# A change to a kernel

A Trainium2 kernel in raw Bass. Each change is traced through the code before it is run; then its result is given, and at the end why.

## The inputs

From the reference program:

~~~python
kernel_name = 'mk_recurrent_d1_jaxref_r4_507147'
_drawn_inputs = setup_inputs
def setup_inputs(seed: int=0):
    np.random.seed(seed)
    _w = jnp.asarray
    def _L0_attn_setup():
        import jax, jax.numpy as jnp
        import numpy as np
        import math
        NUM_RFS = 256
        DIM = 256
        OUT_DIM = 256
        B, S = (4, 512)
        def _rfs(xw, ab, AB, gs):
            dot_products = jnp.einsum('...d,rd->...r', xw, ab[:, None] * gs)
            correction = (0.5 * jnp.sum(xw * xw, axis=-1))[..., None] * (ab * ab)
            return 1.0 / math.sqrt(NUM_RFS) * AB * jnp.exp(dot_products - correction)
        key = jax.random.key(seed)
        k1, k2, k3, k4 = jax.random.split(key, 4)
        x = jax.random.normal(k1, (B, S, DIM), dtype=jnp.float32) * 0.03
        input_weights = jax.random.normal(k2, (OUT_DIM, DIM), dtype=jnp.float32) * 0.03
        xis = jax.random.uniform(k3, (NUM_RFS,), dtype=jnp.float32) * 0.5
        proj_matrix = jax.random.normal(k4, (NUM_RFS, DIM), dtype=jnp.float32)
        return {'x': x, 'input_weights': input_weights, 'xis': xis, 'proj_matrix': proj_matrix}
    _L0_attn_in = _L0_attn_setup()
    def _L0_ffn_setup():
        import jax, jax.numpy as jnp
        import numpy as np
        D_IN, D_HID = (256, 1024)
        def _ternary(key, shape):
            return jax.random.randint(key, shape, -1, 2).astype(jnp.float32)
        def _tlin(x, w, s):
            return jnp.einsum('bsi,oi->bso', x, w) * s
        key = jax.random.key(seed)
        ks = jax.random.split(key, 12)
        inv = lambda fan: 1.0 / np.sqrt(fan).astype(np.float32)
        return {'x': jax.random.normal(ks[0], (4, 512, D_IN), dtype=jnp.float32), 'w1_w': _ternary(ks[1], (D_HID, D_IN)), 'w1_s': jax.random.uniform(ks[2], (D_HID,), dtype=jnp.float32) * inv(D_IN), 'w2_w': _ternary(ks[3], (D_HID, D_IN)), 'w2_s': jax.random.uniform(ks[4], (D_HID,), dtype=jnp.float32) * inv(D_IN), 'h1_w': _ternary(ks[5], (D_HID, D_HID)), 'h1_s': jax.random.uniform(ks[6], (D_HID,), dtype=jnp.float32) * inv(D_HID), 'h2_w': _ternary(ks[7], (D_HID, D_HID)), 'h2_s': jax.random.uniform(ks[8], (D_HID,), dtype=jnp.float32) * inv(D_HID), 'w3_w': _ternary(ks[9], (D_IN, D_HID)), 'w3_s': jax.random.uniform(ks[10], (D_IN,), dtype=jnp.float32) * inv(D_HID)}
    _L0_ffn_in = _L0_ffn_setup()
    _d = {'L0_attn_x': _L0_attn_in['x'], 'L0_attn_input_weights': _L0_attn_in['input_weights'], 'L0_attn_xis': _L0_attn_in['xis'], 'L0_attn_proj_matrix': _L0_attn_in['proj_matrix'], 'L0_ffn_w1_w': _L0_ffn_in['w1_w'], 'L0_ffn_w1_s': _L0_ffn_in['w1_s'], 'L0_ffn_w2_w': _L0_ffn_in['w2_w'], 'L0_ffn_w2_s': _L0_ffn_in['w2_s'], 'L0_ffn_h1_w': _L0_ffn_in['h1_w'], 'L0_ffn_h1_s': _L0_ffn_in['h1_s'], 'L0_ffn_h2_w': _L0_ffn_in['h2_w'], 'L0_ffn_h2_s': _L0_ffn_in['h2_s'], 'L0_ffn_w3_w': _L0_ffn_in['w3_w'], 'L0_ffn_w3_s': _L0_ffn_in['w3_s']}
    _x0 = _d['L0_attn_x']
    _d['L0_attn_x'] = jax.random.normal(jax.random.fold_in(jax.random.key(seed), 1), (8, 1024, 256), dtype=_x0.dtype)
    del _x0
    return _d
def setup_inputs(seed=0):
    import zlib
    import numpy as np
    out = dict(_drawn_inputs(seed))
    spreads = {}
    factors = {}
    for name, (base, spread) in spreads.items():
        noise = np.random.default_rng([zlib.crc32(name.encode()), seed]).standard_normal(out[name].shape)
        drawn = base * np.exp(spread * noise) if base else spread * noise
        out[name] = jnp.asarray(drawn.astype(out[name].dtype))
    for name, factor in factors.items():
        out[name] = (out[name] * factor).astype(out[name].dtype)
    return out
~~~

## The kernel

This version passes the check below.

~~~python
from contextlib import ExitStack
import concourse.bass as bass
from concourse import mybir
P = 128
D = 256
H = 1024
R = 256
T = 512
NB = T // P
KD = D // P
KH = H // P
Q = KH // 2
RSQRT_SEED = float(0x5F3759DF)
ALU = mybir.AluOpType
ACT = mybir.ActivationFunctionType
F32 = mybir.dt.float32
F32R = mybir.dt.float32r
I32 = mybir.dt.int32
PIECES = ["A11", "A21", "A12", "A22", "S2", "S3", "S4", "S1"]
RING = 8
FLAG_TILE = 7
COUNT = 256
WEIGHTS = 2 * D * H + 2 * H * H + H * D
FAST = [("A11", "b11"), ("A12", "b21"), ("S2", "t2"), ("S1", "t1"), ("S3", "t3"), ("S4", "b22"), ("A22", "t4")]
FAST_ADDS = [False, False, True, False, True, True, True]
SUMS = {"t1": ("b12", "b11"), "t2": ("b22", "t1"), "t3": ("b22", "b12"), "t4": ("b21", "t2")}
class Lane:
    def __init__(self, sem):
        self.sem, self.count, self.todo, self.passed = sem, 0, [], {}
        self.always = self.todo
    def wait(self, *tokens):
        for sem, value in tokens:
            if self.passed.get(id(sem), 0) < value:
                self.passed[id(sem)] = value
                self.todo.append(lambda e, s=sem, v=value: e.wait_ge(s, v))
    def run(self, make):
        self.todo.append(make)
    def mark(self, make):
        self.count += 1
        self.todo.append(lambda e: make(e).then_inc(self.sem, 1))
        return self.sem, self.count
    def part(self):
        self.todo = []
    def play(self, engine, flag, ready):
        for make in self.always:
            make(engine)
        engine.wait_ge(*ready)
        value = engine.value_load(flag)
        with engine.If(value > 0):
            for make in self.todo:
                make(engine)
class Port:
    def __init__(self, sem):
        self.sem, self.count = sem, 0
    def send(self, lane, dst, src):
        self.count += 16
        lane.todo.append(lambda e: e.dma_start(dst, src).then_inc(self.sem, 16))
        return self.sem, self.count
    @property
    def token(self):
        return self.sem, self.count
def build(nc, x, win, proj, cols_in, w3s_in, wT, out):
    NH = x.shape[0] // T
    NT = NH // 2
    with ExitStack() as ctx:
        def sb(name, shape, dt=F32):
            return ctx.enter_context(nc.sbuf_tensor(name, shape, dt))
        def sem(name):
            return ctx.enter_context(nc.semaphore(name))
        w3s = sb("w3s", [P, 2, D])
        cols = sb("cols", [P, 34])
        ident = sb("ident", [P, P])
        ones = sb("ones", [P, 1])
        good = sb("good", [P, COUNT])
        seen = [sb(f"seen{i}", [P, COUNT]) for i in range(2)]
        cube = sb("cube", [P, COUNT])
        odd = sb("odd", [P, 2])
        flags = sb("flags", [1, 1], I32)
        st = sb("st", [P, 2 * NB, 6])
        mv = sb("mv", [P, 2 * NB, 2])
        sm = sb("sm", [P, 4, 2 * NB])
        ssw = sb("ssw", [P, KD])
        ab2 = sb("ab2", [P, KD])
        amp = sb("amp", [P, 3, KD])
        with ExitStack() as first:
            def sf(name, shape, dt=F32):
                return first.enter_context(nc.sbuf_tensor(name, shape, dt))
            w1 = sf("w1", [P, KD, H], F32R)
            w2 = sf("w2", [P, KD, H], F32R)
            w3 = sf("w3", [P, KH, D], F32R)
            PT = sf("PT", [P, 2, KD, R], F32R)
            WS = sf("WS", [P, 2, KD, D], F32R)
            ring = [sf(f"ring{i}", [P, T], F32R) for i in range(RING)]
            quad = [sf(f"quad{i}", [P, Q, T]) for i in range(7)]
            split = [sf(f"split{i}", [P, Q, 2, T], F32R) for i in range(2)]
            F = sf("F", [P, 2 * KD, 2, T], F32R)
            xT = [sf(f"xT{j}", [P, KD, 2, T], F32R) for j in range(2)]
            xin = [sf(f"xin{j}", [P, NB, D]) for j in range(2)]
            s2 = sf("s2", [P, 2, NB, D])
            ry = sf("ry", [P, 2, NB, D])
            qrow = [sf(f"qrow{j}", [P, T]) for j in range(2)]
            stage = [sf(f"stage{i}", [P, T]) for i in range(2)]
        gw1 = sb("gw1", [P, KD, H])
        gw2 = sb("gw2", [P, KD, H])
        gh = [sb(f"gh{i}", [P, KH, H]) for i in range(2)]
        gw3 = sb("gw3", [P, KH, D])
        gxT = sb("gxT", [P, KD, T])
        gact = [sb(f"gact{i}", [P, KH, T]) for i in range(2)]
        gstage = sb("gstage", [P, T])
        gxin, gres, gs, gy = (sb(n, [P, NB, D]) for n in ("gxin", "gres", "gs", "gy"))
        ps = ctx.enter_context(nc.psum_tensor("ps", [P, 8, T], F32))
        hs = [nc.dram_tensor(f"hs{layer}", [Q, P, len(PIECES), T], F32).ap() for layer in range(2)]
        w3d = nc.dram_tensor("w3d", [P, KH * D], F32).ap()
        s_h = nc.dram_tensor("s_h", [NH, P, NB, D], F32).ap()
        s = [s2[:, j, :, :] for j in range(2)]
        res, yt = ry[:, 0, :, :], ry[:, 1, :, :]
        pe, act, dve, pool = (Lane(sem(n)) for n in ("s_pe", "s_act", "s_dve", "s_pool"))
        sp = Lane(None)
        def port(name):
            return Port(sem(name))
        d_x = [port(f"d_x{j}") for j in range(2)]
        d_res, d_cols, d_pj, d_wi, d_w3s, d_w3 = (port(n) for n in ("d_res", "d_cols", "d_pj", "d_wi", "d_w3s", "d_w3"))
        d_w12 = [port(f"d_w12{i}") for i in range(4)]
        d_ring = [port(f"d_ring{i}") for i in range(RING)]
        d_w3d = port("d_w3d")
        d_land = [port(f"d_land{i}") for i in range(5)]
        copied = {(layer, j): port(f"copied{layer}{j}") for layer in range(2) for j in range(2)}
        stored = [port(f"stored{i}") for i in range(5)]
        d_out = port("d_out")
        d_s = [port(f"d_s{j}") for j in range(2)]
        d_seen = [port(f"d_seen{i}") for i in range(2)]
        x_h = x.rearrange("(h p b) d -> h p b d", p=P, b=NB)
        o_h = out.rearrange("(h p b) d -> h p b d", p=P, b=NB)
        def scale_col(layer, m):
            return cols[:, 8 * layer + m:8 * layer + m + 1]
        xis = cols[:, 32:34]
        free = [[] for _ in range(8)]
        def cast(dst, src, *tokens, func=ACT.Identity, scale=1.0):
            act.wait(*tokens)
            return act.mark(lambda e: e.activation(dst, src, func, scale=scale))
        def vv(dst, a, b, op, *tokens):
            dve.wait(*tokens)
            return dve.mark(lambda e: e.tensor_tensor(dst, a, b, op))
        def vs(dst, a, s1, s2, op0, op1, *tokens):
            dve.wait(*tokens)
            if op1 is None:
                return dve.mark(lambda e: e.tensor_scalar(dst, a, s1, None, op0))
            return dve.mark(lambda e: e.tensor_scalar(dst, a, s1, s2, op0, op1))
        def vst(dst, a, scalar, b, op0, op1, *tokens):
            dve.wait(*tokens)
            return dve.mark(lambda e: e.scalar_tensor_tensor(out=dst, in0=a, scalar=scalar, in1=b, op0=op0, op1=op1))
        def vcopy(dst, src, *tokens):
            dve.wait(*tokens)
            return dve.mark(lambda e: e.tensor_copy(dst, src))
        def mm(dst, stat, mov, start, stop, loose=False):
            pe.run(lambda e: e.matmul(dst, stat, mov, start=start, stop=stop, skip_group_check=loose))
        def mm_mark(dst, stat, mov, start, stop, loose=False):
            return pe.mark(lambda e: e.matmul(dst, stat, mov, start=start, stop=stop, skip_group_check=loose))
        def group(dst, terms, first=True, last=True, loose=False):
            for n, (stat, mov) in enumerate(terms[:-1]):
                mm(dst, stat, mov, first and n == 0, False, loose)
            stat, mov = terms[-1]
            return mm_mark(dst, stat, mov, first and len(terms) == 1, last, loose)
        def turn(dst, src, blk, n=NB):
            for b in range(n):
                def one(e, b=b):
                    return e.transpose(dst[:, b * P:(b + 1) * P], src[:, b, blk * P:(blk + 1) * P], ident[:, :])
                if b + 1 < n:
                    pe.run(one)
            return pe.mark(one)
        xin_free = [[], []]
        xn_done, norm_done, xT_hi, xT_lo, qrow_done, xT_free = {}, {}, {}, {}, {}, {}
        qrow_free = [[], []]
        stage_free = [[], []]
        at_stage = [0]
        def load_x(h):
            sp.wait(*xin_free[h % 2])
            return d_x[h % 2].send(sp, xin[h % 2][:, :, :], x_h[h])
        def stats_tasks(halves):
            n0, n1 = 4 * (halves[0] % 2), 4 * (halves[-1] % 2) + 4
            var, y, u, q = (sm[:, i, n0:n1] for i in range(4))
            box = {}
            def means(h, b):
                i = 4 * (h % 2) + b
                if b == 0:
                    dve.wait(d_x[h % 2].token)
                dve.run(lambda e: e.bn_stats(st[:, i, :], xin[h % 2][:, b, :]))
                box["st"] = dve.mark(lambda e: e.bn_stats(st[:, i + 1, :], xin[h % 2][:, b + 1, :]))
            def aggregate():
                dve.wait(box["st"])
                for i in range(n0, n1):
                    box["mv"] = dve.mark(lambda e, i=i: e.bn_aggr(mv[:, i, :], st[:, i, :]))
            def seed():
                a = vs(var, mv[:, n0:n1, 1], 1e-5, None, ALU.add, None, box["mv"])
                a = vs(y.bitcast(I32), var.bitcast(I32), 1, None, ALU.logical_shift_right, None, a)
                box["y"] = vs(y.bitcast(I32), y.bitcast(I32), -1.0, RSQRT_SEED, ALU.mult, ALU.add, a)
            def newton():
                a = vst(u, y, -0.5, y, ALU.mult, ALU.mult, box["y"])
                a = vv(u, u, var, ALU.mult, a)
                box["y"] = vst(y, u, 1.5, y, ALU.add, ALU.mult, a)
            def normalise(h, b):
                j = h % 2
                for c in (b, b + 1):
                    xn_done[h] = vs(xin[j][:, c, :], xin[j][:, c, :], mv[:, 4 * j + c, 0:1], sm[:, 1, 4 * j + c:4 * j + c + 1],
                                    ALU.subtract, ALU.mult, box["y"])
            def norms():
                a = vv(q, mv[:, n0:n1, 1], y, ALU.mult, box["y"])
                box["q"] = vst(q, q, -0.5 * D, y, ALU.mult, ALU.mult, a)
            out = [lambda h=h, b=b: means(h, b) for h in halves for b in (0, 2)]
            out += [aggregate, seed, newton, newton, newton]
            out += [lambda h=h, b=b: normalise(h, b) for h in halves for b in (0, 2)]
            out += [norms]
            for h in halves:
                norm_done[h] = lambda: box["q"]
            return out
        def turn_rows(h, banks):
            j = h % 2
            for kd in range(KD):
                pe.wait(xn_done[h], *free[banks[kd]])
                tok = turn(ps[:, banks[kd], :], xin[j], kd)
                hi = cast(xT[j][:, kd, 0, :], ps[:, banks[kd], :], tok, *xT_free.get(h - 2, []))
                xT_lo[h] = vv(xT[j][:, kd, 1, :], ps[:, banks[kd], :], xT[j][:, kd, 0, :].bitcast(F32), ALU.subtract, hi)
                free[banks[kd]] = [xT_lo[h]]
            xin_free[j] = [tok]
        def turn_norms(h, bank):
            j = h % 2
            pe.wait(norm_done[h](), *free[bank])
            for b in range(NB):
                i = 4 * j + b
                tok = mm_mark(ps[:, bank, b * P:(b + 1) * P], sm[:, 3, i:i + 1].to_broadcast([P, P]), ident[:, :], True, True)
            qrow_done[h] = cast(qrow[j][:, :], ps[:, bank, :], tok, *qrow_free[j])
            free[bank] = [qrow_done[h]]
        w_round = {}
        def w12_ready(m):
            return [w_round[n, m // Q] for n in range(2)]
        def gated_step(h, m, pair, dst, *tokens):
            j = h % 2
            pe.wait(xT_lo[h], *w12_ready(m), *free[pair[0]])
            a = group(ps[:, pair[0], :], [(w1[:, k, m * P:(m + 1) * P], xT[j][:, k, g, :]) for k in range(KD) for g in range(2)])
            pe.wait(*free[pair[1]])
            b = group(ps[:, pair[1], :], [(w2[:, k, m * P:(m + 1) * P], xT[j][:, k, g, :]) for k in range(KD) for g in range(2)])
            i = at_stage[0] % 2
            at_stage[0] += 1
            silu = cast(stage[i][:, :], ps[:, pair[0], :], a, *stage_free[i], func=ACT.Silu, scale=scale_col(0, m))
            free[pair[0]] = [silu]
            done = vst(dst, ps[:, pair[1], :], scale_col(1, m), stage[i][:, :], ALU.mult, ALU.mult, b, silu, *tokens)
            free[pair[1]] = [done]
            stage_free[i] = [done]
            return done
        def dots(h, banks):
            j = h % 2
            for r in range(KD):
                pe.wait(xT_lo[h], *free[banks[r]])
                tok = group(ps[:, banks[r], :], [(PT[:, wh, kd, r * P:(r + 1) * P], xT[j][:, kd, g, :])
                                                 for kd in range(KD) for wh in range(2) for g in range(2)])
                i = at_stage[0] % 2
                at_stage[0] += 1
                ex = vst(stage[i][:, :], qrow[j][:, :], ab2[:, r:r + 1], ps[:, banks[r], :], ALU.mult, ALU.add,
                         tok, qrow_done[h], *stage_free[i])
                free[banks[r]] = [ex]
                e = cast(stage[i][:, :], stage[i][:, :], ex, func=ACT.Exp)
                f = F[:, KD * j + r, :, :]
                hi = cast(f[:, 0, :], stage[i][:, :], e, *f_free)
                feat[h] = vv(f[:, 1, :], stage[i][:, :], f[:, 0, :].bitcast(F32), ALU.subtract, hi)
                stage_free[i] = [feat[h]]
            qrow_free[j] = [ex]
            xT_free[h] = [tok]
        f_free, feat, mixed = [], {}, {}
        s_free = [[], []]
        yt_free, res_free = [], []
        def mix(h, banks):
            j = h % 2
            pe.wait(feat[h], ws_done[0])
            for b in range(NB):
                bank = banks[b // 2]
                pe.wait(*free[bank])
                tok = group(ps[:, bank, (b % 2) * D:(b % 2 + 1) * D],
                            [(F[:, KD * j + r, g, b * P:(b + 1) * P], WS[:, w, r, :]) for r in range(KD) for g in range(2) for w in range(2)])
                if b % 2:
                    mixed[h] = cast(in_rows(s[j], b // 2), ps[:, bank, :], tok, *s_free[j])
                    free[bank] = [mixed[h]]
            f_free[:] = [tok]
            sp.wait(mixed[h])
            s_stored[j] = d_s[j].send(sp, s_h[h], s[j][:, :, :])
        s_stored = [None, None]
        def in_rows(v, i):
            return v[:, 2 * i:2 * i + 2, :].rearrange("p a b -> p (a b)")
        ws_done = [None]
        pieces = [(layer, name, k) for _ in range(NT) for layer in range(2) for name, _ in FAST for k in range(Q)]
        fed = [0]
        ring_free = [[] for _ in range(RING)]
        piece_stored = {}
        w_kpm = {n: w.rearrange("(k p) m -> p k m", p=P) for n, w in wT.items()}
        def feed():
            n = fed[0]
            if n == len(pieces):
                return
            fed[0] += 1
            layer, name, k = pieces[n]
            p = PIECES.index(name)
            src = hs[layer][k][:, p, :]
            sp.wait(*piece_stored[layer, k, p // 2 if p < Q else 2])
            sp.wait(*ring_free[n % RING])
            d_ring[n % RING].send(sp, ring[n % RING][:, :].bitcast(F32), src)
        taken = [0]
        def ring_step(m, bank, slot, first, last, *tokens):
            pe.wait(*free[bank], *tokens)
            for k in range(Q):
                n = taken[0] + k
                i = n % RING
                pe.wait((d_ring[i].sem, 16 * (n // RING + 1)))
                for g in range(2):
                    begins, ends = first and k == 0 and g == 0, last and k == Q - 1 and g == 1
                    args = ps[:, bank, :], ring[i][:, m * P:(m + 1) * P], slot[:, k, g, :], begins, ends, True
                    if g == 1 and (k == Q - 1 or m == Q - 1):
                        tok = mm_mark(*args)
                    else:
                        mm(*args)
                if m == Q - 1:
                    ring_free[i] = [tok]
                    feed()
            if m == Q - 1:
                taken[0] += Q
            return tok
        slots = [split[0], split[1], F]
        slot_free = [[], [], f_free]
        quad_free = [[] for _ in range(7)]
        def high(i, src, g, *tokens):
            return cast(slots[i][:, 2 * g:2 * g + 2, 0, :], src[:, 2 * g:2 * g + 2, :], *tokens, *slot_free[i])
        def low(i, src, g, hi):
            return vv(slots[i][:, 2 * g:2 * g + 2, 1, :], src[:, 2 * g:2 * g + 2, :],
                      slots[i][:, 2 * g:2 * g + 2, 0, :].bitcast(F32), ALU.subtract, hi)
        def pairwise(dst, a, b, op, g, *tokens):
            return vv(dst[:, 2 * g:2 * g + 2, :], a[:, 2 * g:2 * g + 2, :], b[:, 2 * g:2 * g + 2, :], op, *tokens)
        v_ident = pool.mark(lambda e: e.memset(ident[:, :], 0.0))
        v_ones = pool.mark(lambda e: e.memset(ones[:, :], 1.0))
        pool.wait(v_ident)
        c_ident = pool.mark(lambda e: e.affine_select(out=ident[:, :], in_=ident[:, :], compare_op=ALU.not_equal, fill=1.0,
                                                      base=0, pattern=[[-1, P]], channel_multiplier=1))
        pool.mark(lambda e: e.memset(good[:, :], 0.0))
        side = quad[6][:, :, :].rearrange("p a b -> p (a b)")
        pj = side[:, 0:512].rearrange("p (a b) -> p a b", a=KD)
        wi = side[:, 512:1024].rearrange("p (a b) -> p a b", a=KD)
        WF = side[:, 1024:1536].rearrange("p (a b) -> p a b", a=KD)
        qw = side[:, 1536:1792]
        QBw = side[:, 1792:2048].rearrange("p (a b) -> p a b", a=KD)
        load_x(0)
        d_cols.send(sp, cols[:, :], cols_in)
        lands = {}
        for half in range(2):
            for n, name in enumerate(("w1", "w2")):
                lands[n, half] = quad[(1, 4)[n]][:, 2 * half:2 * half + 2, :]
                d_w12[2 * n + half].send(sp, lands[n, half], w_kpm[name][:, :, half * T:(half + 1) * T])
        load_x(1)
        d_pj.send(sp, pj, proj.rearrange("(a p) d -> p a d", p=P))
        d_wi.send(sp, wi, win.rearrange("(a p) d -> p a d", p=P))
        d_w3s.send(sp, w3s[:, 0, :], w3s_in)
        d_w3s.send(sp, w3s[:, 1, :], w3s_in)
        def copy_raw(lane, layer):
            rows = wT[("h1", "h2")[layer]].rearrange("(j k p) (i c) -> j i k p c", j=2, p=P, i=2)
            for j in range(2):
                for i in range(2):
                    copied[layer, j].send(lane, hs[layer][:, :, 2 * j + i, :], rows[j, i])
                for k in range(Q):
                    piece_stored[layer, k, j] = [copied[layer, j].token]
        copy_raw(sp, 0)
        d_w3d.send(sp, w3d.rearrange("p (k d) -> p k d", k=KH), w_kpm["w3"])
        sp.wait(d_w3d.token)
        d_w3.send(sp, w3[:, :, :].rearrange("p k d -> p (k d)").bitcast(F32), w3d)
        def factory():
            wide = [v.rearrange("p a b d -> p (a b d)").rearrange("p (n c) -> p n c", n=Q) for v in (s2[:, :, :, :], ry[:, :, :, :])]
            bufs = wide + [quad[0][:, :, :], res, yt]
            use = [0, 1, 2, 0] + Q * [3, 4]
            todo = [(0, k, 0, T) for k in range(Q)] + [(1, k, c, T // 2) for k in range(Q) for c in (0, T // 2)]
            landed = {}
            def load(n):
                layer, k, c, width = todo[n]
                v = wT[("h1", "h2")[layer]].rearrange("(j k p) (i c) -> k p j i c", j=2, p=P, i=2)[k]
                before = stored[1 if n in (4, 5) else use[n]]
                if before.count:
                    pool.wait(before.token)
                for j in range(2):
                    landed[n] = d_land[use[n]].send(pool, bufs[use[n]][:, 2 * j:2 * j + 2, :], v[:, j, :, c:c + width])
            def both(dst, a, b, op):
                pool.wait(pool.mark(lambda e: e.tensor_tensor(dst, a, b, op)))
            def make(n):
                layer, k, c, width = todo[n]
                a11, a21, a12, a22 = (bufs[use[n]][:, i, :] for i in range(4))
                pool.wait(landed[n])
                both(a22, a21, a22, ALU.add)
                both(a21, a11, a21, ALU.subtract)
                both(a11, a22, a11, ALU.subtract)
                both(a12, a12, a11, ALU.subtract)
                tok = stored[use[n]].send(pool, hs[layer][k][:, Q:2 * Q, c:c + width], bufs[use[n]])
                piece_stored.setdefault((layer, k, 2), []).append(tok)
            pool.wait(*(v.token for v in d_w12))
            for n in range(3):
                load(n)
            for n in range(len(todo)):
                make(n)
                if n == 1:
                    load(3)
                if n == 2:
                    load(4)
                    load(5)
                if n == 3:
                    copy_raw(pool, 1)
                if 5 <= n < len(todo) - 1:
                    load(n + 1)
            s_free[0][:] = s_free[1][:] = [stored[0].token]
            yt_free[:] = res_free[:] = [stored[3].token, stored[4].token]
            quad_free[0] = [stored[2].token]
        def count_good():
            chunks = [w_kpm[n][:, k, c:c + COUNT] for n in ("h1", "h2", "w1", "w2", "w3")
                      for k in range(w_kpm[n].shape[1]) for c in range(0, w_kpm[n].shape[2], COUNT)]
            assert len(chunks) * COUNT * P == WEIGHTS
            def step(dst, a, b, op):
                pool.wait(pool.mark(lambda e: e.tensor_tensor(dst, a, b, op)))
            d_seen[0].send(pool, seen[0][:, :], chunks[0])
            for n in range(len(chunks)):
                if n + 1 < len(chunks):
                    d_seen[(n + 1) % 2].send(pool, seen[(n + 1) % 2][:, :], chunks[n + 1])
                v = seen[n % 2][:, :]
                pool.wait((d_seen[n % 2].sem, 16 * (n // 2 + 1)))
                step(cube[:, :], v, v, ALU.mult)
                step(cube[:, :], cube[:, :], v, ALU.mult)
                step(cube[:, :], cube[:, :], v, ALU.subtract)
                pool.wait(pool.mark(lambda e: e.tensor_scalar(cube[:, :], cube[:, :], 0.0, None, ALU.is_equal)))
                step(good[:, :], good[:, :], cube[:, :], ALU.add)
            return pool.sem, pool.count
        factory()
        for _ in range(RING):
            feed()
        counted = count_good()
        counted_odd = [None]
        def count_odd():
            dve.wait(counted)
            a = dve.mark(lambda e: e.reduce_sum(odd[:, 0:1], good[:, :], mybir.AxisListType.X))
            counted_odd[0] = vs(odd[:, 1:2], odd[:, 0:1], -1.0, float(WEIGHTS // P), ALU.mult, ALU.add, a)
        def raise_flag(bank):
            pe.wait(counted_odd[0], v_ones, *free[bank])
            tok = mm_mark(ps[0:1, bank, 0:1], odd[:, 1:2], ones[:, :], True, True)
            a = vcopy(flags[0:1, 0:1], ps[0:1, bank, 0:1], tok)
            free[bank] = [a]
            return a
        act.wait(d_cols.token)
        a_ab = act.mark(lambda e: e.activation(amp[:, 0, :], xis, ACT.Exp))
        for half in range(2):
            for n, w in enumerate((w1, w2)):
                w_round[n, half] = cast(w[:, :, half * T:(half + 1) * T], lands[n, half], d_w12[2 * n + half].token)
        quad_free[1] = quad_free[4] = [w_round[1, 1]]
        for task in stats_tasks([0]):
            task()
        pe.wait(c_ident)
        turn_rows(0, (0, 1))
        PAIRS = [(6, 7), (4, 5), (2, 3), (6, 7), (4, 5), (0, 1), (2, 3), (6, 7)] + 2 * [(4, 5), (0, 1), (2, 3), (6, 7)]
        PAIRS0 = [((6, 7), (4, 5), (2, 3))[n % 3] for n in range(2 * KH)]
        def gated(t, h, where, side):
            done = {}
            for m in range(KH):
                q = where[m // Q]
                for task in side.get(m, []):
                    task()
                pair = (PAIRS if t else PAIRS0)[KH * (h % 2) + m]
                done[m] = gated_step(h, m, pair, quad[q][:, m % Q, :], *quad_free[q])
            return [done[m] for m in range(Q)], [done[m + Q] for m in range(Q)]
        made_w = {}
        def scale_proj():
            for a in range(KD):
                made_w["pj"] = cast(pj[:, a, :], pj[:, a, :], d_pj.token, d_cols.token, func=ACT.Copy, scale=xis[:, a:a + 1])
        def turn_proj():
            pe.wait(made_w["pj"], *free[0])
            for kd in range(KD):
                tok = turn(ps[:, 0, kd * R:(kd + 1) * R], pj, kd, KD)
            two = ps[:, 0, :].rearrange("p (a b) -> p a b", a=2)
            hi = cast(PT[:, 0, :, :], two, tok)
            made_w["PT"] = vv(PT[:, 1, :, :], two, PT[:, 0, :, :].bitcast(F32), ALU.subtract, hi)
            free[0] = [made_w["PT"]]
        wt_hi, wt_lo = F[:, 0:KD, 0, 0:D], F[:, 0:KD, 1, 0:D]
        def turn_win():
            pe.wait(d_wi.token, *free[1])
            for kd in range(KD):
                tok = turn(ps[:, 1, kd * D:(kd + 1) * D], wi, kd, KD)
            two = ps[:, 1, :].rearrange("p (a b) -> p a b", a=2)
            hi = cast(wt_hi, two, tok)
            made_w["wt"] = vv(wt_lo, two, wt_hi.bitcast(F32), ALU.subtract, hi)
            free[1] = [made_w["wt"]]
        def norms_win():
            act.wait(d_wi.token)
            for a in range(KD):
                sq = act.mark(lambda e, a=a: e.activation(WF[:, 0, :], wi[:, a, :], ACT.Square, accum_out=ssw[:, a:a + 1]))
                act.wait(sq)
            dve.wait(sq)
            for b in range(KD):
                made_w["qb"] = vs(QBw[:, b, :], ssw[:, b:b + 1].to_broadcast([P, P]), -0.5, None, ALU.mult, None)
            made_w["sq"] = sq
            made_w["a2"] = vv(ab2[:, :], xis, xis, ALU.mult, d_cols.token)
            b1 = vs(amp[:, 1, :], amp[:, 0, :], 1.0 / 16.0, None, ALU.mult, None, a_ab)
            made_w["b2"] = vv(amp[:, 2, :], amp[:, 1, :], amp[:, 1, :], ALU.mult, b1)
        def turn_norms_win():
            pe.wait(made_w["qb"], *free[0])
            tok = turn(ps[:, 0, 0:D], QBw, 0, KD)
            made_w["q"] = vcopy(qw, ps[:, 0, 0:D], tok)
            free[0] = [made_w["q"]]
        def dots_win():
            pe.wait(made_w["PT"], made_w["wt"], *free[1])
            for r in range(KD):
                tok = group(ps[:, 1, r * D:(r + 1) * D], [(PT[:, wh, kd, r * P:(r + 1) * P], F[:, kd, g, 0:D])
                                                          for kd in range(KD) for wh in range(2) for g in range(2)])
            f_free[:] = [tok]
            for r in range(KD):
                made_w["ex", r] = vst(WF[:, r, :], qw, ab2[:, r:r + 1], ps[:, 1, r * D:(r + 1) * D], ALU.mult, ALU.add,
                                      tok, made_w["q"], made_w["a2"], made_w["sq"])
            free[1] = [made_w["ex", r]]
        def features_win():
            for r in range(KD):
                e = cast(WF[:, r, :], WF[:, r, :], made_w["ex", r], func=ACT.Exp)
                f = vs(WF[:, r, :], WF[:, r, :], amp[:, 2, r:r + 1], None, ALU.mult, None, e, made_w["b2"])
                hi = vcopy(WS[:, 0, r, :], WF[:, r, :], f)
                ws_done[0] = vv(WS[:, 1, r, :], WF[:, r, :], WS[:, 0, r, :].bitcast(F32), ALU.subtract, hi)
            quad_free[6] = [ws_done[0]]
        fills = []
        def fill():
            if fills:
                fills.pop(0)()
        class Layer:
            def __init__(self, n, at, made, slot):
                self.n, self.at, self.made, self.slot = n, dict(at, t3=at["b12"], t4=at["t2"]), made, slot
                self.ready = {}
                for name in SUMS:
                    made[name] = [None] * Q
            def subtract(self, name, g):
                p, q = SUMS[name]
                old = quad_free[self.at[name]] if name in ("t1", "t2") else []
                tok = vv(*(quad[self.at[v]][:, 2 * g:2 * g + 2, :] for v in (name, p, q)), ALU.subtract,
                         self.made[p][2 * g + 1], self.made[q][2 * g + 1], *old)
                self.made[name][2 * g] = self.made[name][2 * g + 1] = tok
            def split(self, name, g, i=None):
                if i is None:
                    i = (self.slot + [v for _, v in FAST].index(name)) % 2
                src = quad[self.at[name]]
                hi = high(i, src, g, self.made[name][2 * g + 1])
                self.ready[name] = low(i, src, g, hi)
                if name in ("t3", "b22", "t4") or i == 2:
                    quad_free[self.at[name]] = [self.ready[name]]
        def product_layer(L, C, jobs):
            v, b11, b21, t1 = (quad[L.at[n]] for n in ("v", "b11", "b21", "t1"))
            ready, late = L.ready, []
            copied, u2, u3 = [None] * Q, [None] * Q, [None] * Q
            def gelu(name, m, q, tok):
                def one():
                    C.made[name][m] = cast(q[:, m, :], q[:, m, :], tok, func=ACT.Gelu, scale=scale_col(2 + L.n, Q * (name[1] == "2") + m))
                late.append(one)
            for w, (_, name) in enumerate(FAST):
                bank0 = 4 * (w % 2)
                i = (L.slot + w) % 2
                for m in range(Q):
                    for task in jobs.get((w, m), []):
                        task()
                    bank = bank0 + m
                    tok = ring_step(m, bank, slots[i], not FAST_ADDS[w], w in (1, 5, 6), ready[name])
                    if m == Q - 1:
                        slot_free[i] = [tok]
                    here = ps[:, bank, :]
                    begun = late[:]
                    late.clear()
                    if w == 0:
                        copied[m] = cast(v[:, m, :], here, tok, *quad_free[L.at["v"]])
                        free[bank] = [copied[m]]
                    elif w == 1:
                        c = vv(v[:, m, :], here, v[:, m, :], ALU.add, tok, copied[m])
                        free[bank] = [c]
                        gelu("b11", m, v, c)
                    elif w == 2:
                        u2[m] = cast(b11[:, m, :], here, tok, ready["b11"], L.made["t1"][Q - 1])
                        free[bank] = [u2[m]]
                    elif w == 4:
                        u3[m] = cast(t1[:, m, :], here, tok, ready["t1"], L.made["t2"][Q - 1])
                        free[bank] = [u3[m]]
                        c = vv(t1[:, m, :], ps[:, Q + m, :], t1[:, m, :], ALU.add, u3[m])
                        free[Q + m] = [c]
                        gelu("b22", m, t1, c)
                    elif w == 5:
                        c = vv(b11[:, m, :], here, b11[:, m, :], ALU.add, tok, u2[m])
                        free[bank] = [c]
                        gelu("b12", m, b11, c)
                    elif w == 6:
                        C.made["b21"][m] = cast(b21[:, m, :], here, tok, ready["b21"], L.made["t4"][Q - 1],
                                                func=ACT.Gelu, scale=scale_col(2 + L.n, Q + m))
                        free[bank] = [C.made["b21"][m]]
                    for one in begun:
                        one()
        y_done = {}
        ORDER = [("b11", 0, 0), ("b22", 1, 1), ("b12", 1, 0), ("b21", 0, 1)]
        def down(t, C, between):
            begun = set()
            use = [2, C.slot, 1 - C.slot, 2]
            for n, (name, j, kq) in enumerate(ORDER):
                slot = slots[use[n]]
                pe.wait(C.ready[name], d_w3.token)
                last = j in begun
                for b in range(NB):
                    bank = 2 * j + b // 2
                    pe.wait(*free[bank])
                    terms = [(slot[:, k, g, b * P:(b + 1) * P], w3[:, Q * kq + k, :]) for k in range(Q) for g in range(2)]
                    tok = group(ps[:, bank, (b % 2) * D:(b % 2 + 1) * D], terms, not last and b % 2 == 0, last, True)
                    if last and b % 2:
                        y_done[2 * t + j, b // 2] = tok
                begun.add(j)
                slot_free[use[n]][:] = [tok]
                if n < 2:
                    nxt = ORDER[n + 2][0]
                    for g in range(2):
                        C.split(nxt, g, use[n + 2])
                    quad_free[C.at[nxt]] = [C.ready[nxt]]
                between(n)
        y_tok = {}
        def scale_y(h):
            j = h % 2
            sp.wait(*res_free)
            d_res.send(sp, res[:, :, :], x_h[h])
            for i in range(2):
                y_tok[h, i] = vv(in_rows(yt, i), ps[:, 2 * j + i, :], w3s[:, :, :].rearrange("p a b -> p (a b)"), ALU.mult,
                                 y_done[h, i], d_w3s.token, *yt_free)
                free[2 * j + i] = [y_tok[h, i]]
        def silu_y(h):
            y_tok[h] = cast(yt[:, :, :], yt[:, :, :], y_tok[h, 1], func=ACT.Silu)
        def gate_y(h):
            j = h % 2
            y_tok[h] = vv(yt[:, :, :], yt[:, :, :], s[j][:, :, :], ALU.mult, y_tok[h], mixed[h])
            s_free[j] = [y_tok[h], s_stored[j]]
        def store_y(h):
            c = vv(res[:, :, :], res[:, :, :], yt[:, :, :], ALU.add, y_tok[h], d_res.token)
            yt_free[:] = [c]
            sp.wait(c)
            d_out.send(sp, o_h[h], res[:, :, :])
            res_free[:] = [d_out.token]
        flag_ready = [None]
        for t in range(NT):
            h0, h1 = 2 * t, 2 * t + 1
            at = dict(b11=2, b21=3, b12=4, b22=5, v=0, t1=1, t2=6) if t == 0 else next_at
            L0 = Layer(0, at, {}, 0)
            own = {"b11": at["v"], "b12": at["b11"], "b22": at["t1"], "b21": at["b21"]}
            L1 = Layer(1, dict(own, v=at["t2"], t1=at["b12"], t2=at["b22"]), {n: [None] * Q for n in own}, 1)
            at = L1.at
            own = {"b11": at["v"], "b12": at["b11"], "b22": at["t1"], "b21": at["b21"]}
            C = Layer(2, dict(own, t2=None), {n: [None] * Q for n in own}, 0)
            next_at = dict(b11=at["b12"], b21=at["b22"], b12=at["t2"], b22=own["b11"], v=own["b22"], t1=own["b12"], t2=own["b21"])
            def split(L, name, g, i=None):
                return lambda: L.split(name, g, i)
            def sub(L, name, g):
                return lambda: L.subtract(name, g)
            if t == 0:
                stats1 = stats_tasks([1])
                side = {m: stats1[2 * m:2 * m + 2] for m in range(KH)}
                side[1].append(scale_proj)
                side[2].append(lambda: turn_norms(0, 0))
                side[4].append(turn_proj)
                side[5].append(turn_win)
            else:
                side = {0: [lambda: silu_y(h0 - 1)], 1: [lambda: gate_y(h0 - 1)], 2: [lambda: store_y(h0 - 1)],
                        3: [lambda: scale_y(h0 - 2), lambda: silu_y(h0 - 2)], 5: [lambda: gate_y(h0 - 2)], 6: [lambda: store_y(h0 - 2)]}
            L0.made["b11"], L0.made["b21"] = gated(t, h0, (L0.at["b11"], L0.at["b21"]), side)
            if t == 0:
                turn_rows(1, (0, 1))
                turn_norms(1, 0)
                norms_win()
            side = {0: [split(L0, "b11", 0)], 1: [split(L0, "b11", 1)], 2: [split(L0, "b21", 0)], 3: [split(L0, "b21", 1)]}
            if t == 0:
                side[2].append(turn_norms_win)
                side[4] = [dots_win]
            L0.made["b12"], L0.made["b22"] = gated(t, h1, (L0.at["b12"], L0.at["b22"]), side)
            dots(h0, (4, 5))
            if t == 0:
                features_win()
            dots(h1, (6, 7))
            if t + 1 < NT:
                load_x(h0 + 2)
                load_x(h1 + 2)
                fills += stats_tasks([h0 + 2, h1 + 2])
            else:
                fills.append(count_odd)
            def mixes():
                mix(h0, (4, 5))
                mix(h1, (6, 7))
            product_layer(L0, L1, {
                (0, 0): [sub(L0, "t1", 0), sub(L0, "t1", 1)], (0, 1): [sub(L0, "t2", 0)], (0, 2): [sub(L0, "t2", 1)], (0, 3): [sub(L0, "t3", 0)],
                (1, 0): [split(L0, "t2", 0), split(L0, "t2", 1), mixes, sub(L0, "t3", 1)], (1, 1): [sub(L0, "t4", 0)], (1, 2): [sub(L0, "t4", 1)],
                (2, 0): [split(L0, "t1", 0)], (2, 1): [split(L0, "t1", 1)], (2, 2): [fill, fill], (2, 3): [fill, fill],
                (3, 0): [split(L0, "t3", 0)], (3, 1): [split(L0, "t3", 1)], (3, 2): [fill, fill], (3, 3): [fill, fill],
                (4, 0): [split(L0, "b22", 0)], (4, 1): [split(L0, "b22", 1)],
                (5, 0): [split(L0, "t4", 0)], (5, 1): [split(L0, "t4", 1)], (5, 2): [fill],
                (6, 0): [split(L1, "b11", 0)], (6, 1): [split(L1, "b11", 1)], (6, 2): [sub(L1, "t1", 0)], (6, 3): [sub(L1, "t1", 1)]})
            product_layer(L1, C, {
                (0, 0): [split(L1, "b21", 0)], (0, 1): [split(L1, "b21", 1)], (0, 2): [sub(L1, "t2", 0)], (0, 3): [sub(L1, "t2", 1)],
                (1, 0): [split(L1, "t2", 0)], (1, 1): [split(L1, "t2", 1)], (1, 2): [sub(L1, "t3", 0)],
                (2, 0): [split(L1, "t1", 0)], (2, 1): [split(L1, "t1", 1)], (2, 2): [sub(L1, "t3", 1)], (2, 3): [sub(L1, "t4", 0)],
                (3, 0): [split(L1, "t3", 0)], (3, 1): [split(L1, "t3", 1)], (3, 2): [sub(L1, "t4", 1)], (3, 3): [split(C, "b11", 0, 2)],
                (4, 0): [split(L1, "b22", 0)], (4, 1): [split(L1, "b22", 1)], (4, 3): [split(C, "b11", 1, 2)],
                (5, 0): [split(L1, "t4", 0)], (5, 1): [split(L1, "t4", 1)], (5, 2): [fill, fill], (5, 3): [fill, fill],
                (6, 0): [split(C, "b22", 0, C.slot)], (6, 1): [split(C, "b22", 1, C.slot)], (6, 2): [fill, fill], (6, 3): [fill, fill, fill, fill]})
            quad_free[C.at["b22"]] = [C.ready["b22"]]
            assert not fills
            def between(n):
                if t == FLAG_TILE and n == 0:
                    flag_ready[0] = raise_flag(7)
                if t + 1 < NT and n == 0:
                    turn_rows(h0 + 2, (4, 5))
                    turn_norms(h0 + 2, 6)
                if t + 1 < NT and n == 2:
                    turn_rows(h1 + 2, (7, 4))
                    turn_norms(h1 + 2, 5)
                if n == 2:
                    scale_y(h1)
            down(t, C, between)
        for h in (2 * NT - 1, 2 * NT - 2):
            if h % 2 == 0:
                scale_y(h)
            silu_y(h)
            gate_y(h)
            store_y(h)
        sp.wait(d_out.token)
        lanes = (pe, act, dve, pool)
        ends = [(lane.sem, lane.count) for lane in lanes]
        for lane in (*lanes, sp):
            lane.part()
        sp.wait(*ends, *(v.token for v in stored))
        g_w = port("g_w")
        for dst, name in ((gw1, "w1"), (gw2, "w2"), (gh[0], "h1"), (gh[1], "h2"), (gw3, "w3")):
            for k in range(w_kpm[name].shape[1]):
                g_w.send(sp, dst[:, k, :], w_kpm[name][:, k, :])
        g_x, g_res, g_s, g_out = (port(n) for n in ("g_x", "g_res", "g_s", "g_out"))
        pe.wait(g_w.token)
        free = [[] for _ in range(8)]
        var, y, u = (sm[:, i, 0:NB] for i in range(3))
        last_x, last_out, last_s = [], [], []
        def layer_of(dst, weights, src, done, func, col):
            for m in range(KH):
                bank = 2 + m % 4
                pe.wait(done, *free[bank])
                tok = group(ps[:, bank, :], [(weights[:, k, m * P:(m + 1) * P], src[:, k, :]) for k in range(src.shape[1])])
                a = cast(dst[:, m, :], ps[:, bank, :], tok, func=func, scale=scale_col(col, m))
                free[bank] = [a]
            return a
        for h in range(NH):
            sp.wait(*last_x)
            g_x.send(sp, gxin[:, :, :], x_h[h])
            sp.wait(*last_out)
            g_res.send(sp, gres[:, :, :], x_h[h])
            sp.wait(*last_s)
            g_s.send(sp, gs[:, :, :], s_h[h])
            dve.wait(g_x.token)
            for b in range(NB):
                a = dve.mark(lambda e, b=b: e.bn_stats(st[:, b, :], gxin[:, b, :]))
                dve.wait(a)
                a = dve.mark(lambda e, b=b: e.bn_aggr(mv[:, b, :], st[:, b, :]))
            a = vs(var, mv[:, 0:NB, 1], 1e-5, None, ALU.add, None, a)
            a = vs(y.bitcast(I32), var.bitcast(I32), 1, None, ALU.logical_shift_right, None, a)
            a = vs(y.bitcast(I32), y.bitcast(I32), -1.0, RSQRT_SEED, ALU.mult, ALU.add, a)
            for _ in range(3):
                a = vst(u, y, -0.5, y, ALU.mult, ALU.mult, a)
                a = vv(u, u, var, ALU.mult, a)
                a = vst(y, u, 1.5, y, ALU.add, ALU.mult, a)
            for b in range(NB):
                a = vs(gxin[:, b, :], gxin[:, b, :], mv[:, b, 0:1], sm[:, 1, b:b + 1], ALU.subtract, ALU.mult, a)
            for kd in range(KD):
                pe.wait(a, *free[kd])
                tok = turn(ps[:, kd, :], gxin, kd)
                turned = cast(gxT[:, kd, :], ps[:, kd, :], tok)
                free[kd] = [turned]
            last_x = [tok]
            for m in range(KH):
                ba, bb = 2 + 2 * (m % 2), 3 + 2 * (m % 2)
                pe.wait(turned, *free[ba], *free[bb])
                group(ps[:, ba, :], [(gw1[:, k, m * P:(m + 1) * P], gxT[:, k, :]) for k in range(KD)])
                tok = group(ps[:, bb, :], [(gw2[:, k, m * P:(m + 1) * P], gxT[:, k, :]) for k in range(KD)])
                a = cast(gstage[:, :], ps[:, ba, :], tok, *([b] if m else []), func=ACT.Silu, scale=scale_col(0, m))
                b = vst(gact[0][:, m, :], ps[:, bb, :], scale_col(1, m), gstage[:, :], ALU.mult, ALU.mult, a)
                free[ba] = free[bb] = [b]
            a = layer_of(gact[1], gh[0], gact[0], b, ACT.Gelu, 2)
            a = layer_of(gact[0], gh[1], gact[1], a, ACT.Gelu, 3)
            pe.wait(a)
            for b in range(NB):
                bank = 6 + b % 2
                pe.wait(*free[bank])
                tok = group(ps[:, bank, 0:D], [(gact[0][:, k, b * P:(b + 1) * P], gw3[:, k, :]) for k in range(KH)])
                a = vv(gy[:, b, :], ps[:, bank, 0:D], w3s[:, 0, :], ALU.mult, tok)
                free[bank] = [a]
            a = cast(gy[:, :, :], gy[:, :, :], a, func=ACT.Silu)
            a = vv(gy[:, :, :], gy[:, :, :], gs[:, :, :], ALU.mult, a, g_s.token)
            last_s = [a]
            a = vv(gres[:, :, :], gres[:, :, :], gy[:, :, :], ALU.add, a, g_res.token)
            sp.wait(a)
            g_out.send(sp, o_h[h], gres[:, :, :])
            last_out = [g_out.token]
        sp.wait(g_out.token)
        block = ctx.enter_context(nc.Block())
        flag = flags[0:1, 0:1]
        @block.sync
        def _(e):
            sp.play(e, flag, flag_ready[0])
        @block.gpsimd
        def _(e):
            pool.play(e, flag, flag_ready[0])
        @block.tensor
        def _(e):
            pe.play(e, flag, flag_ready[0])
        @block.scalar
        def _(e):
            act.play(e, flag, flag_ready[0])
        @block.vector
        def _(e):
            dve.play(e, flag, flag_ready[0])
def kernel(**inputs):
    import numpy as np
    import concourse.bacc as bacc
    from concourse.bass_utils import run_bass_kernel_spmd as run
    a = {k.removeprefix("L0_"): np.asarray(v) for k, v in inputs.items()}
    x = a["attn_x"]
    def by_partition(v):
        return v.reshape(-1, P).T
    arrays = {
        "in_x": x.reshape(-1, D),
        "in_win": a["attn_input_weights"],
        "in_proj": a["attn_proj_matrix"],
        "in_cols": np.concatenate([by_partition(a[n]) for n in
                                   ("ffn_w1_s", "ffn_w2_s", "ffn_h1_s", "ffn_h2_s", "attn_xis")], axis=1),
        "in_w3s": np.broadcast_to(a["ffn_w3_s"], (P, D)),
    }
    for n in ("w1", "w2", "h1", "h2", "w3"):
        arrays["in_" + n] = a[f"ffn_{n}_w"].T
    arrays = {k: np.ascontiguousarray(v) for k, v in arrays.items()}
    nc = bacc.Bacc("TRN2", target_bir_lowering=False, num_devices=1)
    t = {k: nc.dram_tensor(k, v.shape, mybir.dt.from_np(v.dtype), kind="ExternalInput").ap()
         for k, v in arrays.items()}
    out = nc.dram_tensor("out_0", arrays["in_x"].shape, F32, kind="ExternalOutput").ap()
    build(nc, t["in_x"], t["in_win"], t["in_proj"], t["in_cols"], t["in_w3s"],
          {n: t["in_" + n] for n in ("w1", "w2", "h1", "h2", "w3")}, out)
    r = run(nc, [arrays], core_ids=[0])
    return r.results[0]["out_0"].reshape(x.shape)
~~~

## The check

Each version is built for the chip and then run in the instruction-level simulator with its race detector on. The run must end, and the outputs must be finite and agree with the reference within bounds. A version can fail by a data race, a semaphore race, a deadlock, NaN or inf, wrong values, a read of memory that it has not written, or a refusal by the build. The simulator fills memory that was never written with NaN and refuses most reads of bytes that still belong to an earlier tile.

## Change 1, to the kernel above

~~~diff
--- before.py
+++ after.py
@@ -370,7 +370,7 @@
         def factory():
             wide = [v.rearrange("p a b d -> p (a b d)").rearrange("p (n c) -> p n c", n=Q) for v in (s2[:, :, :, :], ry[:, :, :, :])]
             bufs = wide + [quad[0][:, :, :], res, yt]
-            use = [0, 1, 2, 0] + Q * [3, 4]
+            use = [0, 1, 2, 1] + Q * [3, 4]
             todo = [(0, k, 0, T) for k in range(Q)] + [(1, k, c, T // 2) for k in range(Q) for c in (0, T // 2)]
             landed = {}
             def load(n):
~~~

### Trace

1. The diff has one hunk, in `factory()`: `use = [0, 1, 2, 0] + Q * [3, 4]` becomes `use = [0, 1, 2, 1] + Q * [3, 4]`. Work item n = 3 moves from buffer 0 to buffer 1. It touches `bufs[0]`, `bufs[1]`, semaphores `d_land[0]`/`d_land[1]`, `stored[0]`/`stored[1]`, and the tokens taken from them. No shape changes.

2. What memory is each buffer? `bufs = wide + [quad[0][:, :, :], res, yt]`. `wide[0]` is `s2`, `wide[1]` is all of `ry` viewed as [128, 4, 512], that is 2048 floats per partition. `res, yt = ry[:, 0, :, :], ry[:, 1, :, :]`, 1024 floats each. So `bufs[3]` is floats 0 to 1023 of `bufs[1]` (its pieces 0 and 1), and `bufs[4]` is floats 1024 to 2047 (pieces 2 and 3). Item 3 now lives in the bytes of buffers 3 and 4.

3. First trips. `load(0)`, `load(1)`, `load(2)` find `before.count` equal to 0 and send into buffers 0, 1, 2, two DMAs each, so `d_land[0..2]` reach 32. `make(0)` and `make(1)` wait for 32, compute, and each sends one store, giving `stored[0]` = 16 and `stored[1]` = 16.

4. `if n == 1: load(3)`. Could this overwrite item 1 before it is stored? `before = stored[use[3]]` is `stored[1]` with token 16, so `pool.wait(before.token)` holds the load until the store of item 1 has read `ry`. That line closes this overlap. The landing token is `(d_land[1], 64)`; item 1's wait for 32 was passed before the new increments were issued, so no two loads share the count in flight.

5. `make(2)` works on `quad[0]` and waits only on `landed[2]`. Then `if n == 2:` runs `load(4)` and `load(5)`. `before = stored[1 if n in (4, 5) else use[n]]` is `stored[1]`, whose count is still 16, because `make(3)` has not yet sent. `Lane.wait` has 16 recorded in `passed` from step 4, so nothing is emitted at all.

6. Does anything else hold `load(4)` behind item 3? It sends two DMAs into `res` with `d_land[3]`, and `load(5)` two into `yt` with `d_land[4]`. `load(3)` wrote the same `ry` bytes with `d_land[1]`, and no wait for `(d_land[1], 64)` stands between them: that wait is the first line of `make(3)`, which comes next in the loop. All three loads are issued from Pool. The Trainium skill's page on DMA states that two DMAs through the same engine or queue are not ordered, and that the completion semaphore is the ordering to use. So two sets of writes to `ry` are unordered.

7. Following on to `make(3)`: `pool.wait(landed[3])` requires 64 on `d_land[1]` only. The four `both(...)` calls then read and write pieces 0 to 3 of `ry`, while the DMAs of items 4 and 5 may be writing those bytes; their semaphores are first waited on in `make(4)` and `make(5)`. This is a second unordered pair, a compute access against a DMA write. The store of item 3 then reads `ry`, and `make(4)` updates `res` in place with no wait for `stored[1]` = 32, a third pair. In the previous version item 3 sat in `s2`, and the `stored[1]` wait for n = 4, 5 covered the only user of `ry`.

8. Values would suffer as well: item 3 is layer 0, k = 3, whose sums could be formed from layer 1 pieces.

9. Remaining places. n = 5: `load(6)` waits for `stored[3]` = 16, which covers item 4's store in `res`. Middle, n = 8: `load(9)` uses buffer 4 and waits for item 7's store. The last item is n = 11, with no load after it. `s_free` now takes `stored[0].token` = 16, right for one store from `s2`. `quad_free[0]` is unchanged. `piece_stored[0, 3, 2]` gets the token (`stored[1]`, 32), and `sp.wait` before feeding requires it; that value cannot be met by other increments. No cycle of waits arises, since every awaited DMA is issued earlier.

10. Forecast: the unordered writes into `ry` by `load(3)` and `load(4)`/`load(5)` exist on every run of the code, and the race detector should report them before any output is compared. Wrong values rank behind that; NaN, deadlock and a build refusal have no support in the lines traced.

Verdict before the run: it fails with a data race (chance of passing: 2 in 100).

### Result

The version failed with a data race.

~~~text
RaceCondition: Single-core race (core 0)
WRITE(ry) without proper synchronization with prior op WRITE(ry) that updates d_land1 to 48, but this WRITE only waited on d_land1 >= 32. Both are SDMA packets (numbered per (queue, engine) ring, over the whole run, in the order their producers registered them): prior is packets on SWDGE queue 0 (qPoolDynamic) engines 0,1,2,3,4,5,6,7,8,9,10,11,12,13,14,15 (#8 on engine 0); current is packets on SWDGE queue 0 (qPoolDynamic) engines 0,1,2,3,4,5,6,7,8,9,10,11,12,13,14,15 (#11 on engine 0): same ring (engine 0), but no packet from #8 up to (not including) #11 carries DMB or WB, and a bit on the la [cut]
Prior Instruction I-1286 :  PL DMACopy wait:S[stored1]>=16 out=[dt.float32@ry_set:[[2048, 128], [1, 1024]]] in=[dt.float32@in_h1_set+393216:[[1024, 128], [1, 1024]]] queue=qPoolDynamic mode=Copy oob_is_err=True cce_op=AluOpType.bypass single_packet=False ant_dge_precooked=False  update:S[d_land1]+=16
Current Instruction I-1298 :  PL DMACopy out=[dt.float32@ry_set:[[2048, 128], [256, 2], [1, 256]]] in=[dt.float32@in_h2_set:[[512, 256], [1, 1], [1, 256]]] queue=qPoolDynamic mode=Copy oob_is_err=True cce_op=AluOpType.bypass single_packet=False ant_dge_precooked=False  update:S[d_land3]+=16
~~~

## Trying a fix

Steps 5 and 6 found it: I-1286, raising `d_land1` to 48, is the first DMA of `load(3)`; I-1298, updating `d_land3`, is the first of `load(4)`. Pool had waited only for `d_land1` at 32. The message is cut after its ring explanation.

~~~diff
--- before.py
+++ after.py
@@ -401,5 +401,5 @@
                 if n == 1:
                     load(3)
-                if n == 2:
+                if n == 3:
                     load(4)
                     load(5)
~~~

Issued after `make(3)`, `load(4)` and `load(5)` take the token `(stored[1], 32)`. That store follows the sums, which waited for `d_land[1]` at 64, so every use of `ry` by item 3 precedes both loads. `load(6)` still comes at n = 5, after `make(4)` has sent its store. The wait depends only on earlier Pool work, so no cycle appears; a hidden fault elsewhere is the small remaining risk. Chance of passing: 94 in 100.

The patched version passed the check.

The pass bears out that the order is now there: `make(3)`'s wait for `d_land[1]` at 64 comes before both loads, which closes the reported write pair, and the wait at 32 puts item 3's store before them. The patched version was not run on a chip. The message printed above is cut inside its ring explanation, not after it. The patch cures the fault and keeps item 3 in `bufs[1]`. It gives up the overlap of `load(4)` and `load(5)` with item 3's work, which its use of `ry` requires. The printed code shows no second place to mend.

## Why change 1 failed

The deciding rule is the Trainium skill's, on its DMA page: a shared queue does not order one DMA's write after an earlier DMA's write to the same bytes, and the completion semaphore is the ordering to use; here no wait for the earlier DMA's completion semaphore came before the later one was issued. Before the change item 3 sat in `s2`, so the wait for `stored[1]` at 16 covered item 1, the only earlier item in `ry`. A chip could mix the items' data too (not run).

The trace in hindsight. The forecast was right, and steps 5 and 6 decided it. Step 5's "waits only on `landed[2]`" is false: each of the four `both(...)` calls in `make(2)` also waits on Pool's own mark. That does not change the race. Step 6's "first line of `make(3)`" is false: that wait follows the unpacking of `todo[n]` and of `bufs`, though it is the first wait emitted there. The result settles the write pair. The pairs of step 7 and the values of step 8 were not reported; the patched version removes those pairs with the same wait at 32.

To carry over. When a staging item is moved to another buffer, list every buffer that views the same bytes, and check that each later load into those bytes is ordered after the moved item's store, here by a wait for that store's count or by a wait that itself follows one. A count taken before that store is issued does not cover it.
